# A change to a kernel

A Trainium2 kernel in Tile for eight cores. Each change is traced through the code before it is run; then its result is given, and at the end why.

## The inputs

From the reference program:

~~~python
kernel_name = 'mk_flamingo_gated_d1_seqx_r8_f89165'
~~~

The reference program's inputs, by name, type and shape, before any split over the cores:

~~~text
x: bfloat16 [4, 256, 128]
ctx_1024: bfloat16 [4, 512, 128]
g_xattn: bfloat16 [1]
g_ffn: bfloat16 [1]
L0_xattn_ln_g: bfloat16 [128]
L0_xattn_ln_b: bfloat16 [128]
L0_xattn_cln_g: bfloat16 [128]
L0_xattn_cln_b: bfloat16 [128]
L0_xattn_Wq: bfloat16 [128, 1024]
L0_xattn_Wkv: bfloat16 [128, 128]
L0_xattn_Wo: bfloat16 [1024, 128]
L0_xattn_Wff1: bfloat16 [128, 1024]
L0_xattn_Wff2: bfloat16 [512, 128]
L0_ffn_gate_w: bfloat16 [8, 128]
L0_ffn_correction_bias: bfloat16 [8]
L0_ffn_Wg: bfloat16 [8, 128, 64]
L0_ffn_Wu: bfloat16 [8, 128, 64]
L0_ffn_Wd: bfloat16 [8, 64, 128]
L0_ffn_Wg_s: bfloat16 [128, 64]
L0_ffn_Wu_s: bfloat16 [128, 64]
L0_ffn_Wd_s: bfloat16 [64, 128]
~~~

## The kernel

This version passes the check below.

~~~python
import concourse.tile as tile
from concourse import mybir, bass
F32 = mybir.dt.float32
F16 = mybir.dt.float16
BF = mybir.dt.bfloat16
AF = mybir.ActivationFunctionType
ALU = mybir.AluOpType
ET = mybir.EngineType
EPS = 1e-5
PAD = -1e30
DROP = -3e38
def input_shard_spec():
    return {
        "x": (("core_a", "core_b"), "hbm", None),
        "ctx_1024": (("core_a", "core_b"), None, None),
    }
def kernel(tc, ins, outs):
    nc = tc.nc
    P = 128
    V, A, G, PE = nc.vector, nc.scalar, nc.gpsimd, nc.tensor
    ins = {k: h[tuple(slice(None) for _ in h.shape)] for k, h in ins.items()}
    with tc.sbuf_pool(name="sb", bufs=1) as sb, tc.psum_pool(name="ps", bufs=1) as ps:
        def T(shape, dt, name):
            return sb.tile(shape, dt, name=name)
        def row(n):
            return ins[n].unsqueeze(0)
        with tc.manual_schedule(engines={ET.PE, ET.Activation, ET.DVE, ET.Pool, ET.SP}):
            def load(t, src):
                nc.sync.dma_start(out=t, in_=src)
            x = T([P, 128], BF, "x")
            load(x[:], ins["x"][0])
            ctx = T([P, 4, 128], BF, "ctx")
            ctxv = ins["ctx_1024"][0].rearrange("(p a) c -> p a c", a=4)
            load(ctx[:, 0:2, :], ctxv[:, 0:2, :])
            load(ctx[:, 2:4, :], ctxv[:, 2:4, :])
            wq = T([P, 1024], BF, "wq")
            load(wq[:], ins["L0_xattn_Wq"][:, :])
            gxr = T([2, P], BF, "gxr")
            load(gxr[0:1, :], row("L0_xattn_ln_g"))
            load(gxr[1:2, :], row("L0_xattn_ln_b"))
            gcr = T([2, P], BF, "gcr")
            load(gcr[0:1, :], row("L0_xattn_cln_g"))
            load(gcr[1:2, :], row("L0_xattn_cln_b"))
            wkv = T([P, 128], BF, "wkv")
            load(wkv[:], ins["L0_xattn_Wkv"][:, :])
            wff1 = T([P, 1024], BF, "wff1")
            load(wff1[:], ins["L0_xattn_Wff1"][:, :])
            misc = T([1, 10], BF, "misc")
            load(misc[:, 0:1], row("g_xattn"))
            load(misc[:, 1:2], row("g_ffn"))
            load(misc[:, 2:10], row("L0_ffn_correction_bias"))
            gw = T([8, 128], BF, "gw")
            load(gw[:], ins["L0_ffn_gate_w"][:, :])
            wob = T([P, 8, 128], BF, "wob")
            load(wob[:], ins["L0_xattn_Wo"].rearrange("(j p) c -> p j c", j=8))
            wff2 = T([P, 4, 128], BF, "wff2")
            load(wff2[:], ins["L0_xattn_Wff2"].rearrange("(p a) c -> p a c", a=4))
            wg = T([P, 8, 64], BF, "wg")
            load(wg[:], ins["L0_ffn_Wg"].rearrange("e h i -> h e i"))
            wu = T([P, 8, 64], BF, "wu")
            load(wu[:], ins["L0_ffn_Wu"].rearrange("e h i -> h e i"))
            wsh = T([P, 2, 64], BF, "wsh")
            load(wsh[:, 0, :], ins["L0_ffn_Wg_s"][:, :])
            load(wsh[:, 1, :], ins["L0_ffn_Wu_s"][:, :])
            wd = T([P, 4, 128], BF, "wd")
            load(wd[:], ins["L0_ffn_Wd"].rearrange("e i h -> (e i) h").rearrange("(p a) h -> p a h", a=4))
            wds = T([64, 128], BF, "wds")
            load(wds[:], ins["L0_ffn_Wd_s"][:, :])
            zero = T([P, 512], BF, "zero")
            V.memset(zero[:], 0.0)
            mhalf = T([P, 8], F32, "mhalf")
            V.memset(mhalf[:], -0.5)
            dum = T([P, 1], F32, "dum")
            A.activation(dum[:], mhalf[:, 0:1], AF.Exp)
            ident32 = T([P, P], F32, "ident32")
            G.memset(ident32[:], 1.0)
            G.affine_select(ident32[:], ident32[:], pattern=[[1, P]], compare_op=ALU.is_equal, fill=0.0, base=0, channel_multiplier=-1)
            ident = T([P, P], BF, "ident")
            V.tensor_copy(ident[:], ident32[:])
            ident16 = T([P, P], F16, "ident16")
            V.tensor_copy(ident16[:], ident32[:])
            ones1 = T([1, P], BF, "ones1")
            V.memset(ones1[:], 1.0)
            v1 = T([P, 4, 65], F16, "v1")
            V.memset(v1[:, :, 64:65], 1.0)
            def dummy(d_p, n, cols=512):
                for _ in range(n):
                    PE.matmul(d_p[:, 0:cols], lhsT=zero[:, 0:128], rhs=zero[:, 0:cols], start=True, stop=True)
            d_p = ps.tile([P, 512], F32, name="d_p", tag="proj")
            dummy(d_p, 8)
            st = T([P, 5, 6], F32, "st")
            mv = T([P, 5, 2], F32, "mv")
            vv = T([P, 5], F32, "vv")
            rr = T([P, 5], F32, "rr")
            xh = T([P, 128], F32, "xh")
            ch = T([P, 4, 128], F16, "ch")
            def stats(i, src):
                V.bn_stats(st[:, i, :], src)
                V.bn_aggr(mv[:, i, :], st[:, i, :])
            def rstd(lo, hi, mul, add):
                G.tensor_scalar(vv[:, lo:hi], mv[:, lo:hi, 1], mul, add, op0=ALU.mult, op1=ALU.add)
                G.tensor_tensor(rr[:, lo:hi], vv[:, lo:hi], mhalf[:, lo:hi], op=ALU.pow)
            def chat(a):
                V.tensor_scalar(ch[:, a, :], ctx[:, a, :], mv[:, a, 0:1], rr[:, a:a + 1], op0=ALU.subtract, op1=ALU.mult)
            stats(4, x[:])
            rstd(4, 5, 1.0 + EPS, EPS * EPS)
            stats(0, ctx[:, 0, :])
            stats(1, ctx[:, 1, :])
            rstd(0, 2, 1.0, EPS)
            V.tensor_scalar(xh[:], x[:], mv[:, 4, 0:1], rr[:, 4:5], op0=ALU.subtract, op1=ALU.mult)
            gx_p = ps.tile([P, 2], BF, name="gx_p", tag="sim", bufs=2)
            xT_p = ps.tile([P, P], F32, name="xT_p", tag="sim", bufs=2)
            PE.transpose(gx_p[:], gxr[:], ident[0:2, 0:2])
            PE.transpose(xT_p[:], xh[:], ident32[:])
            gx = T([P, 2], F32, "gx")
            A.copy(gx[:], gx_p[:])
            stats(2, ctx[:, 2, :])
            stats(3, ctx[:, 3, :])
            rstd(2, 4, 1.0, EPS)
            xhi = T([P, P], F16, "xhi")
            xn32 = T([P, P], F32, "xn32")
            xlo = T([P, P], F16, "xlo")
            A.activation(xhi[:], xT_p[:], AF.Identity, scale=gx[:, 0:1], bias=gx[:, 1:2])
            A.activation(xn32[:], xT_p[:], AF.Identity, scale=gx[:, 0:1], bias=gx[:, 1:2])
            G.tensor_tensor(xlo[:], xn32[:], xhi[:], op=ALU.subtract)
            chat(0)
            chat(1)
            qT = T([P, 8, P], F16, "qT")
            kT = T([P, 4, P], F16, "kT")
            cnT = T([P, 4, P], F16, "cnT")
            q_p = ps.tile([P, 8, P], F32, name="q_p", tag="sim", bufs=2)
            gc_p = ps.tile([P, 2], BF, name="gc_p", tag="av", bufs=2)
            cT_p = ps.tile([P, 4, P], F16, name="cT_p", tag="misc")
            k_p = ps.tile([P, 4, P], F32, name="k_p", tag="av", bufs=2)
            fg_p = ps.tile([P, 4, P], F32, name="fg_p", tag="av", bufs=2)
            gc = T([P, 2], F32, "gc")
            wk2 = T([P, 2, 64], BF, "wk2")
            wk2f = wk2[:].rearrange("p a b -> p (a b)")
            def qmm(lo, hi):
                for j in range(lo, hi):
                    PE.matmul(q_p[:, j, :], lhsT=wq[:, j * P:(j + 1) * P], rhs=xhi[:], start=True, stop=True)
            def ff1(f_p, half, xpart, first):
                for a in range(4):
                    wcol = wff1[:, half * 512 + a:half * 512 + 512:4]
                    PE.matmul(f_p[:, a, :], lhsT=wcol, rhs=xpart[:], start=(first and a == 0), stop=not first, skip_group_check=True)
            dummy(d_p, 1)
            PE.transpose(gc_p[:], gcr[:], ident[0:2, 0:2])
            A.copy(gc[:], gc_p[:])
            qmm(0, 2)
            PE.transpose(cT_p[:, 0, :], ch[:, 0, :], ident16[:])
            PE.transpose(cT_p[:, 1, :], ch[:, 1, :], ident16[:])
            qmm(2, 8)
            A.copy(wk2[:], wkv[:, 0:64].unsqueeze(1).broadcast_to([P, 2, 64]))
            V.tensor_scalar(cnT[:, 0:2, :], cT_p[:, 0:2, :], gc[:, 0:1], gc[:, 1:2], op0=ALU.mult, op1=ALU.add)
            PE.matmul(k_p[:, 0:2, :], lhsT=wk2f, rhs=cnT[:, 0:2, :], start=True, stop=True)
            A.copy(qT[:, 0:4, :], q_p[:, 0:4, :])
            A.copy(qT[:, 4:8, :], q_p[:, 4:8, :])
            chat(2)
            chat(3)
            ff1(fg_p, 1, xhi, True)
            V.tensor_copy(kT[:, 0:2, :], k_p[:, 0:2, :])
            PE.transpose(cT_p[:, 2, :], ch[:, 2, :], ident16[:])
            PE.transpose(cT_p[:, 3, :], ch[:, 3, :], ident16[:])
            ff1(fg_p, 1, xlo, False)
            th = T([P, 512], F32, "th")
            A.activation(th[:], fg_p[:].rearrange("p a t -> p (a t)"), AF.Tanh, scale=0.5)
            V.tensor_scalar(cnT[:, 2:4, :], cT_p[:, 2:4, :], gc[:, 0:1], gc[:, 1:2], op0=ALU.mult, op1=ALU.add)
            attn = T([P, 8, 128], F32, "attn")
            ahi = T([P, 8, 128], F16, "ahi")
            alo = T([P, 8, 128], F16, "alo")
            attnT = T([P, 5, 2, P], F16, "attnT")
            attnT32 = T([P, 3, P], F32, "attnT32")
            pt = T([P, 8, 2, 4, P], F16, "pt")
            rinv = T([P, 8, 2], F32, "rinv")
            proj = []
            def sim01(b):
                s_p = ps.tile([P, 2, 2, 2, P], F32, name="s_p", tag="sim", bufs=2)
                for kk in range(2):
                    for j in range(2):
                        for par in range(2):
                            PE.matmul(s_p[:, par, j, kk, :], lhsT=kT[64 * par:64 * par + 64, 2 * b + kk, :],
                                      rhs=qT[64 * par:64 * par + 64, j, :], start=True, stop=True)
                A.activation(pt[:, 0:2, :, 2 * b:2 * b + 2, :].rearrange("p j a k t -> p a j (k t)"),
                             s_p[:].rearrange("p a j k t -> p a j (k t)"), AF.Exp, scale=0.125)
            def sim(j):
                s_p = ps.tile([P, 2, 4, P], F32, name="s_p", tag="sim", bufs=2)
                for kb in range(4):
                    for par in range(2):
                        PE.matmul(s_p[:, par, kb, :], lhsT=kT[64 * par:64 * par + 64, kb, :],
                                  rhs=qT[64 * par:64 * par + 64, j, :], start=True, stop=True)
                A.activation(pt[:, j].rearrange("p a k t -> p (a k t)"), s_p[:].rearrange("p a k t -> p (a k t)"), AF.Exp, scale=0.125)
            def av(j):
                av_p = ps.tile([P, 2, 65], F32, name="av_p", tag="av" if j < 6 else "sim", bufs=2)
                for kb in range(4):
                    for h in range(2):
                        PE.matmul(av_p[:, h, :], lhsT=pt[:, j, h, kb, :], rhs=v1[:, kb, :],
                                  start=(kb == 0 and h == 0), stop=(kb == 3), skip_group_check=True)
                V.reciprocal(rinv[:, j, :], av_p[:, :, 64])
                V.tensor_tensor(attn[:, j].rearrange("p (h d) -> p h d", h=2), av_p[:, :, 0:64], rinv[:, j, :].unsqueeze(2).broadcast_to([P, 2, 64]), op=ALU.mult)
                if j < 5:
                    G.tensor_copy(ahi[:, j], attn[:, j])
                    G.tensor_tensor(alo[:, j], attn[:, j], ahi[:, j], op=ALU.subtract)
            def trans(j):
                if j < 5:
                    aT_p = ps.tile([P, 2, P], F16, name="aT_p", tag="misc")
                    PE.transpose(aT_p[:, 0, :], ahi[:, j, :], ident16[:])
                    PE.transpose(aT_p[:, 1, :], alo[:, j, :], ident16[:])
                    V.tensor_copy(attnT[:, j], aT_p[:])
                else:
                    aT32_p = ps.tile([P, P], F32, name="aT32_p", tag="av", bufs=2)
                    PE.transpose(aT32_p[:], attn[:, j, :], ident32[:])
                    V.tensor_copy(attnT32[:, j - 5], aT32_p[:])
            def oproj(j):
                if j < 5:
                    for h in range(2):
                        PE.matmul(proj[0][:], lhsT=attnT[:, j, h, :], rhs=wob[:, j, :], start=(j == 0 and h == 0), stop=False)
                else:
                    PE.matmul(proj[0][:], lhsT=attnT32[:, j - 5, :], rhs=wo[:, j - 5, :], start=False, stop=(j == 7))
            def ff2(f):
                for a in range(4):
                    PE.matmul(proj[0][:], lhsT=f[:, a * P:(a + 1) * P], rhs=wff2[:, a, :], start=False, stop=False)
            sim01(0)
            fu_p = ps.tile([P, 4, P], F32, name="fu_p", tag="proj")
            PE.matmul(k_p[:, 2:4, :], lhsT=wk2f, rhs=cnT[:, 2:4, :], start=True, stop=True)
            V.tensor_copy(kT[:, 2:4, :], k_p[:, 2:4, :])
            ff1(fu_p, 0, xhi, True)
            ff1(fu_p, 0, xlo, False)
            sim01(1)
            v_p = ps.tile([P, 4, 64], F32, name="v_p", tag="misc")
            for a in range(4):
                PE.matmul(v_p[:, a, :], lhsT=cnT[:, a, :], rhs=wkv[:, 64:128], start=True, stop=True)
            V.tensor_copy(v1[:, :, 0:64], v_p[:])
            sim(2)
            sg = T([P, 512], F32, "sg")
            ff32 = T([P, 512], F32, "ff32")
            V.scalar_tensor_tensor(sg[:], th[:], 1.0, fg_p[:].rearrange("p a t -> p (a t)"), op0=ALU.add, op1=ALU.mult)
            V.scalar_tensor_tensor(ff32[:], sg[:], 0.5, fu_p[:].rearrange("p a t -> p (a t)"), op0=ALU.mult, op1=ALU.mult)
            prm_p = ps.tile([P, 32], F32, name="prm_p", tag="misc")
            PE.matmul(prm_p[:, 0:10], lhsT=ones1[:], rhs=misc[:], start=True, stop=True)
            PE.matmul(prm_p[:, 10:18], lhsT=gw[:], rhs=ident[0:8, 0:8], start=True, stop=True)
            prm = T([P, 18], F32, "prm")
            V.tensor_copy(prm[:], prm_p[:, 0:18])
            avg = T([P, P], F32, "avg")
            G.memset(avg[:], 1.0 / 128)
            sim(3)
            av(0)
            av(1)
            ffhi = T([P, 512], F16, "ffhi")
            fflo = T([P, 512], F16, "fflo")
            tg = T([P, 2], F32, "tg")
            sim(4)
            A.activation(tg[:], prm[:, 0:2], AF.Tanh)
            gm_p = ps.tile([P, 8], F32, name="gm_p", tag="misc")
            PE.matmul(gm_p[:], lhsT=avg[:], rhs=prm[:, 10:18], start=True, stop=True)
            gwc = T([P, 8], F32, "gwc")
            V.tensor_tensor(gwc[:], prm[:, 17:9:-1], gm_p[:, ::-1], op=ALU.subtract)
            av(2)
            sim(5)
            wo = T([P, 3, 128], F32, "wo")
            trans(0)
            av(3)
            G.tensor_copy(ffhi[:], ff32[:])
            sim(6)
            proj.append(ps.tile([P, 128], F32, name="proj_p", tag="proj"))
            oproj(0)
            trans(1)
            av(4)
            G.tensor_copy(wo[:], wob[:, 5:8])
            G.tensor_tensor(fflo[:], ff32[:], ffhi[:], op=ALU.subtract)
            sim(7)
            A.activation(dum[:], mhalf[:, 0:1], AF.Sigmoid)
            oproj(1)
            trans(2)
            av(5)
            ff2(ffhi)
            trans(3)
            av(6)
            oproj(2)
            trans(5)
            oproj(3)
            trans(4)
            av(7)
            trans(6)
            oproj(5)
            oproj(4)
            ff2(fflo)
            oproj(6)
            trans(7)
            oproj(7)
            cbr = T([P, 8], F32, "cbr")
            G.tensor_copy(cbr[:], prm[:, 9:1:-1])
            tg25 = T([P, 1], F32, "tg25")
            G.tensor_scalar(tg25[:], tg[:, 1:2], 2.5, 0.0, op0=ALU.mult, op1=ALU.add)
            proj_p = proj[0]
            gs = T([P, 12], F32, "gs")
            G.memset(gs[:], PAD)
            m1 = T([P, 12], F32, "m1")
            G.memset(m1[:], PAD)
            sfc = T([P, 12], F32, "sfc")
            G.memset(sfc[:], PAD)
            m2 = T([P, 12], F32, "m2")
            G.memset(m2[:], PAD)
            x1 = T([P, 128], F32, "x1")
            V.scalar_tensor_tensor(x1[:], proj_p[:], tg[:, 0:1], x[:], op0=ALU.mult, op1=ALU.add)
            dt_p = ps.tile([P, 512], F32, name="dt_p", tag="sim", bufs=2)
            dummy(dt_p, 2)
            x1T_p = ps.tile([P, P], F32, name="x1T_p", tag="misc")
            PE.transpose(x1T_p[:], x1[:], ident32[:])
            st1 = T([P, 6], F32, "st1")
            mv1 = T([P, 2], F32, "mv1")
            V.bn_stats(st1[:], x1[:])
            V.bn_aggr(mv1[:], st1[:])
            x1T = T([P, P], F32, "x1T")
            V.tensor_copy(x1T[:], x1T_p[:])
            v1e = T([P, 1], F32, "v1e")
            r1 = T([P, 1], F32, "r1")
            G.tensor_scalar(v1e[:], mv1[:, 1:2], 1.0, EPS, op0=ALU.mult, op1=ALU.add)
            G.tensor_tensor(r1[:], v1e[:], mhalf[:, 0:1], op=ALU.pow)
            l_p = ps.tile([P, 8], F32, name="l_p", tag="proj")
            xs_p = ps.tile([64, 2, 128], F32, name="xs_p", tag="misc")
            dummy(dt_p, 2)
            PE.matmul(l_p[:], lhsT=x1T[:], rhs=gwc[:], start=True, stop=True)
            sco = T([P, 8], F32, "sco")
            A.activation(sco[:], l_p[:], AF.Sigmoid, scale=r1[:, 0:1])
            A.activation(dum[:], mhalf[:, 0:1], AF.Silu)
            for b in range(2):
                PE.matmul(xs_p[:, b, :], lhsT=ident32[:, b::2], rhs=x1[:], start=(b == 0), stop=False, skip_group_check=True)
            z = T([P, 128], BF, "z")
            V.tensor_scalar(z[:], x1[:], mv1[:, 0:1], r1[:, 0:1], op0=ALU.subtract, op1=ALU.mult)
            zT_p = ps.tile([P, P], BF, name="zT_p", tag="av", bufs=2)
            PE.transpose(zT_p[:], z[:], ident[:])
            dummy(dt_p, 2)
            sc = T([P, 8], F32, "sc")
            V.tensor_tensor(sc[:], sco[:], cbr[:], op=ALU.add)
            V.tensor_tensor(gs[:, 0:8].rearrange("p (g k) -> p g k", k=2), sc[:, 0::2].unsqueeze(2).broadcast_to([P, 4, 2]),
                            sc[:, 1::2].unsqueeze(2).broadcast_to([P, 4, 2]), op=ALU.add)
            V.max(m1[:, 0:8], gs[:])
            zT = T([P, P], BF, "zT")
            V.tensor_copy(zT[:], zT_p[:])
            gr = T([P, 12], F32, "gr")
            V.match_replace(gr[:], m1[:, 4:12], gs[:], DROP)
            V.scalar_tensor_tensor(sfc[:, 0:8], gr[:, 0:8], -1e38, sc[:], op0=ALU.is_gt, op1=ALU.mult)
            V.max(m2[:, 0:8], sfc[:])
            sr = T([P, 12], F32, "sr")
            V.match_replace(sr[:], m2[:, 4:12], sfc[:], DROP)
            w = T([P, 8, 16], BF, "w")
            ws = T([P, 1], F32, "ws")
            V.scalar_tensor_tensor(w[:, ::-1, :], sr[:, 0:8].unsqueeze(2).broadcast_to([P, 8, 16]), -1e38, sco[:].unsqueeze(2).broadcast_to([P, 8, 16]), op0=ALU.is_gt, op1=ALU.mult, accum_out=ws[:])
            g_p = ps.tile([P, 4, P], F32, name="g_p", tag="sim", bufs=2)
            u_p = ps.tile([P, 4, P], F32, name="u_p", tag="proj")
            sh_p = ps.tile([64, 2, P], F32, name="sh_p", tag="av", bufs=2)
            wgf = wg[:].rearrange("p e i -> p (e i)")
            wuf = wu[:].rearrange("p e i -> p (e i)")
            for a in range(4):
                PE.matmul(g_p[:, a, :], lhsT=wgf[:, a::4], rhs=zT[:], start=True, stop=True)
            for a in range(4):
                PE.matmul(u_p[:, a, :], lhsT=wuf[:, a::4], rhs=zT[:], start=True, stop=True)
            for k in range(2):
                PE.matmul(sh_p[:, k, :], lhsT=wsh[:, k, :], rhs=zT[:], start=True, stop=True)
            si = [T([P, 2, P], BF, "si0"), T([P, 2, P], BF, "si1")]
            for h in range(2):
                A.activation(si[h][:], g_p[:, 2 * h:2 * h + 2], AF.Silu)
            ssi = T([64, P], F32, "ssi")
            A.activation(ssi[:], sh_p[:, 0, :], AF.Silu)
            sus = T([64, P], F32, "sus")
            A.mul(sus[:], sh_p[:, 1, :], tg[0:64, 1:2])
            shh = T([64, P], BF, "shh")
            G.tensor_tensor(shh[:], ssi[:], sus[:], op=ALU.mult)
            hu = [T([P, 2, P], BF, "hu0"), T([P, 2, P], BF, "hu1")]
            for h in range(2):
                V.tensor_tensor(hu[h][:], si[h][:], u_p[:, 2 * h:2 * h + 2], op=ALU.mult)
            cw_p = ps.tile([P, P], F32, name="cw_p", tag="av", bufs=2)
            PE.matmul(cw_p[:], lhsT=w[:].rearrange("p e i -> p (e i)"), rhs=ident[:], start=True, stop=True)
            ws_p = ps.tile([64, 2], F32, name="ws_p", tag="av", bufs=2)
            for b in range(2):
                PE.matmul(ws_p[:, b:b + 1], lhsT=ident32[:, b::2], rhs=ws[:], start=True, stop=True)
            for b in range(2):
                PE.matmul(xs_p[:, b, :], lhsT=shh[:, b::2], rhs=wds[:], start=False, stop=(b == 1), skip_group_check=True)
            dummy(dt_p, 2)
            xs = T([64, 2, 128], F32, "xs")
            A.copy(xs[:], xs_p[:])
            wse = T([64, 2], F32, "wse")
            V.tensor_scalar(wse[:], ws_p[:], 1.0 / 16, 1e-20, op0=ALU.mult, op1=ALU.add)
            rn = T([64, 2], F32, "rn")
            hw = [T([P, 2, P], BF, "hw0"), T([P, 2, P], BF, "hw1")]
            V.tensor_tensor(hw[0][:], hu[0][:], cw_p[:].unsqueeze(1).broadcast_to([P, 2, P]), op=ALU.mult)
            V.tensor_tensor(hw[1][:], hu[1][:], cw_p[:].unsqueeze(1).broadcast_to([P, 2, P]), op=ALU.mult)
            V.reciprocal(wse[:], wse[:])
            G.tensor_tensor(rn[:], wse[:], tg25[0:64, 0:1].broadcast_to([64, 2]), op=ALU.mult)
            ro_p = ps.tile([64, 2, 512], F32, name="ro_p", tag="sim", bufs=2)
            for h in range(2):
                for b in range(2):
                    for a in range(2):
                        PE.matmul(ro_p[:, b, 0:128], lhsT=hw[h][:, a, b::2], rhs=wd[:, 2 * h + a, :], start=(h == 0 and a == 0), stop=(h == 1 and a == 1), skip_group_check=True)
            x2 = T([64, 2, 128], BF, "x2")
            for b in range(2):
                V.scalar_tensor_tensor(x2[:, b, :], ro_p[:, b, 0:128], rn[:, b:b + 1], xs[:, b, :], op0=ALU.mult, op1=ALU.add)
        every = T([64, 8, 256], BF, "every")
        with tc.collective(replica_groups=[list(range(8))], shared_outs=[every[:]], sems=1) as cc:
            (recv,) = cc.sems
            n = cc.remote_dma_broadcast_einops(every[:], x2[:].rearrange("p b c -> p (b c)"), remote_sem=recv, repeat="R p f -> S p R f")
            cc.wait_inc(recv, n, acquire=[every[:]])
        nc.sync.dma_start(out=outs[0][:, :, :].flatten_outer_dims().rearrange("(r p b) c -> p r (b c)", r=8, p=64), in_=every[:])
~~~

## The check

Each version is built for the chip and then run in the instruction-level simulator with its race detector on. The run must end, and the outputs must be finite and agree with the reference within bounds. A version can fail by a data race, a semaphore race, a deadlock, NaN or inf, wrong values, a read of memory that it has not written, or a refusal by the build. The simulator fills memory that was never written with NaN and refuses most reads of bytes that still belong to an earlier tile. Tile gives a tile its slot at its first write; tiles of one tag take their slots in the order in which the code first writes them, while other ready work may be reordered; a deadlock over slots is found when the kernel is built.

## Change 1, to the kernel above

~~~diff
--- before.py
+++ after.py
@@ -94,19 +94,24 @@
             rr = T([P, 5], F32, "rr")
             xh = T([P, 128], F32, "xh")
             ch = T([P, 4, 128], F16, "ch")
-            def stats(i, src):
-                V.bn_stats(st[:, i, :], src)
-                V.bn_aggr(mv[:, i, :], st[:, i, :])
             def rstd(lo, hi, mul, add):
                 G.tensor_scalar(vv[:, lo:hi], mv[:, lo:hi, 1], mul, add, op0=ALU.mult, op1=ALU.add)
                 G.tensor_tensor(rr[:, lo:hi], vv[:, lo:hi], mhalf[:, lo:hi], op=ALU.pow)
             def chat(a):
                 V.tensor_scalar(ch[:, a, :], ctx[:, a, :], mv[:, a, 0:1], rr[:, a:a + 1], op0=ALU.subtract, op1=ALU.mult)
-            stats(4, x[:])
+            def bn(i, src):
+                V.bn_stats(st[:, i, :], src)
+            def aggr(i):
+                V.bn_aggr(mv[:, i, :], st[:, i, :])
+            bn(4, x[:])
+            aggr(4)
             rstd(4, 5, 1.0 + EPS, EPS * EPS)
-            stats(0, ctx[:, 0, :])
-            stats(1, ctx[:, 1, :])
+            bn(0, ctx[:, 0, :])
+            bn(1, ctx[:, 1, :])
+            aggr(0)
+            aggr(1)
             rstd(0, 2, 1.0, EPS)
+            bn(2, ctx[:, 2, :])
             V.tensor_scalar(xh[:], x[:], mv[:, 4, 0:1], rr[:, 4:5], op0=ALU.subtract, op1=ALU.mult)
             gx_p = ps.tile([P, 2], BF, name="gx_p", tag="sim", bufs=2)
             xT_p = ps.tile([P, P], F32, name="xT_p", tag="sim", bufs=2)
@@ -114,14 +119,14 @@
             PE.transpose(xT_p[:], xh[:], ident32[:])
             gx = T([P, 2], F32, "gx")
             A.copy(gx[:], gx_p[:])
-            stats(2, ctx[:, 2, :])
-            stats(3, ctx[:, 3, :])
+            bn(3, ctx[:, 3, :])
+            aggr(2)
+            aggr(3)
             rstd(2, 4, 1.0, EPS)
             xhi = T([P, P], F16, "xhi")
             xn32 = T([P, P], F32, "xn32")
             xlo = T([P, P], F16, "xlo")
             A.activation(xhi[:], xT_p[:], AF.Identity, scale=gx[:, 0:1], bias=gx[:, 1:2])
-            A.activation(xn32[:], xT_p[:], AF.Identity, scale=gx[:, 0:1], bias=gx[:, 1:2])
             G.tensor_tensor(xlo[:], xn32[:], xhi[:], op=ALU.subtract)
             chat(0)
             chat(1)
@@ -147,23 +152,23 @@
             PE.transpose(gc_p[:], gcr[:], ident[0:2, 0:2])
             A.copy(gc[:], gc_p[:])
             qmm(0, 2)
+            A.copy(wk2[:], wkv[:, 0:64].unsqueeze(1).broadcast_to([P, 2, 64]))
+            A.copy(qT[:, 0:2, :], q_p[:, 0:2, :])
             PE.transpose(cT_p[:, 0, :], ch[:, 0, :], ident16[:])
             PE.transpose(cT_p[:, 1, :], ch[:, 1, :], ident16[:])
             qmm(2, 8)
-            A.copy(wk2[:], wkv[:, 0:64].unsqueeze(1).broadcast_to([P, 2, 64]))
             V.tensor_scalar(cnT[:, 0:2, :], cT_p[:, 0:2, :], gc[:, 0:1], gc[:, 1:2], op0=ALU.mult, op1=ALU.add)
             PE.matmul(k_p[:, 0:2, :], lhsT=wk2f, rhs=cnT[:, 0:2, :], start=True, stop=True)
-            A.copy(qT[:, 0:4, :], q_p[:, 0:4, :])
-            A.copy(qT[:, 4:8, :], q_p[:, 4:8, :])
+            A.activation(xn32[:], xT_p[:], AF.Identity, scale=gx[:, 0:1], bias=gx[:, 1:2])
+            A.copy(kT[:, 1, :], k_p[:, 1, :])
+            A.copy(qT[:, 2:4, :], q_p[:, 2:4, :])
             chat(2)
             chat(3)
             ff1(fg_p, 1, xhi, True)
-            V.tensor_copy(kT[:, 0:2, :], k_p[:, 0:2, :])
+            V.tensor_copy(kT[:, 0, :], k_p[:, 0, :])
             PE.transpose(cT_p[:, 2, :], ch[:, 2, :], ident16[:])
             PE.transpose(cT_p[:, 3, :], ch[:, 3, :], ident16[:])
             ff1(fg_p, 1, xlo, False)
-            th = T([P, 512], F32, "th")
-            A.activation(th[:], fg_p[:].rearrange("p a t -> p (a t)"), AF.Tanh, scale=0.5)
             V.tensor_scalar(cnT[:, 2:4, :], cT_p[:, 2:4, :], gc[:, 0:1], gc[:, 1:2], op0=ALU.mult, op1=ALU.add)
             attn = T([P, 8, 128], F32, "attn")
             ahi = T([P, 8, 128], F16, "ahi")
@@ -213,15 +218,18 @@
             def oproj(j):
                 if j < 5:
                     for h in range(2):
-                        PE.matmul(proj[0][:], lhsT=attnT[:, j, h, :], rhs=wob[:, j, :], start=(j == 0 and h == 0), stop=False)
+                        PE.matmul(proj[0][:], lhsT=attnT[:, j, h, :], rhs=wob[:, j, :], start=False, stop=False)
                 else:
                     PE.matmul(proj[0][:], lhsT=attnT32[:, j - 5, :], rhs=wo[:, j - 5, :], start=False, stop=(j == 7))
-            def ff2(f):
+            def ff2(f, first):
                 for a in range(4):
-                    PE.matmul(proj[0][:], lhsT=f[:, a * P:(a + 1) * P], rhs=wff2[:, a, :], start=False, stop=False)
+                    PE.matmul(proj[0][:], lhsT=f[:, a * P:(a + 1) * P], rhs=wff2[:, a, :], start=(first and a == 0), stop=False)
             sim01(0)
+            th = T([P, 512], F32, "th")
+            A.activation(th[:], fg_p[:].rearrange("p a t -> p (a t)"), AF.Tanh, scale=0.5)
             fu_p = ps.tile([P, 4, P], F32, name="fu_p", tag="proj")
             PE.matmul(k_p[:, 2:4, :], lhsT=wk2f, rhs=cnT[:, 2:4, :], start=True, stop=True)
+            V.tensor_copy(qT[:, 4:8, :], q_p[:, 4:8, :])
             V.tensor_copy(kT[:, 2:4, :], k_p[:, 2:4, :])
             ff1(fu_p, 0, xhi, True)
             ff1(fu_p, 0, xlo, False)
@@ -229,12 +237,16 @@
             v_p = ps.tile([P, 4, 64], F32, name="v_p", tag="misc")
             for a in range(4):
                 PE.matmul(v_p[:, a, :], lhsT=cnT[:, a, :], rhs=wkv[:, 64:128], start=True, stop=True)
-            V.tensor_copy(v1[:, :, 0:64], v_p[:])
-            sim(2)
             sg = T([P, 512], F32, "sg")
             ff32 = T([P, 512], F32, "ff32")
             V.scalar_tensor_tensor(sg[:], th[:], 1.0, fg_p[:].rearrange("p a t -> p (a t)"), op0=ALU.add, op1=ALU.mult)
             V.scalar_tensor_tensor(ff32[:], sg[:], 0.5, fu_p[:].rearrange("p a t -> p (a t)"), op0=ALU.mult, op1=ALU.mult)
+            ffhi = T([P, 512], F16, "ffhi")
+            fflo = T([P, 512], F16, "fflo")
+            G.tensor_copy(ffhi[:], ff32[:])
+            G.tensor_tensor(fflo[:], ff32[:], ffhi[:], op=ALU.subtract)
+            V.tensor_copy(v1[:, :, 0:64], v_p[:])
+            sim(2)
             prm_p = ps.tile([P, 32], F32, name="prm_p", tag="misc")
             PE.matmul(prm_p[:, 0:10], lhsT=ones1[:], rhs=misc[:], start=True, stop=True)
             PE.matmul(prm_p[:, 10:18], lhsT=gw[:], rhs=ident[0:8, 0:8], start=True, stop=True)
@@ -245,45 +257,41 @@
             sim(3)
             av(0)
             av(1)
-            ffhi = T([P, 512], F16, "ffhi")
-            fflo = T([P, 512], F16, "fflo")
             tg = T([P, 2], F32, "tg")
             sim(4)
-            A.activation(tg[:], prm[:, 0:2], AF.Tanh)
             gm_p = ps.tile([P, 8], F32, name="gm_p", tag="misc")
             PE.matmul(gm_p[:], lhsT=avg[:], rhs=prm[:, 10:18], start=True, stop=True)
             gwc = T([P, 8], F32, "gwc")
             V.tensor_tensor(gwc[:], prm[:, 17:9:-1], gm_p[:, ::-1], op=ALU.subtract)
+            proj.append(ps.tile([P, 128], F32, name="proj_p", tag="proj"))
+            ff2(ffhi, True)
             av(2)
+            wo = T([P, 3, 128], F32, "wo")
+            G.tensor_copy(wo[:], wob[:, 5:8])
             sim(5)
-            wo = T([P, 3, 128], F32, "wo")
+            ff2(fflo, False)
             trans(0)
             av(3)
-            G.tensor_copy(ffhi[:], ff32[:])
             sim(6)
-            proj.append(ps.tile([P, 128], F32, name="proj_p", tag="proj"))
             oproj(0)
             trans(1)
             av(4)
-            G.tensor_copy(wo[:], wob[:, 5:8])
-            G.tensor_tensor(fflo[:], ff32[:], ffhi[:], op=ALU.subtract)
             sim(7)
             A.activation(dum[:], mhalf[:, 0:1], AF.Sigmoid)
+            A.activation(tg[:], prm[:, 0:2], AF.Tanh)
             oproj(1)
             trans(2)
             av(5)
-            ff2(ffhi)
+            oproj(2)
             trans(3)
             av(6)
-            oproj(2)
             trans(5)
             oproj(3)
+            av(7)
             trans(4)
-            av(7)
             trans(6)
             oproj(5)
             oproj(4)
-            ff2(fflo)
             oproj(6)
             trans(7)
             oproj(7)
@@ -347,7 +355,7 @@
             ws = T([P, 1], F32, "ws")
             V.scalar_tensor_tensor(w[:, ::-1, :], sr[:, 0:8].unsqueeze(2).broadcast_to([P, 8, 16]), -1e38, sco[:].unsqueeze(2).broadcast_to([P, 8, 16]), op0=ALU.is_gt, op1=ALU.mult, accum_out=ws[:])
             g_p = ps.tile([P, 4, P], F32, name="g_p", tag="sim", bufs=2)
-            u_p = ps.tile([P, 4, P], F32, name="u_p", tag="proj")
+            u_p = ps.tile([P, 4, P], BF, name="u_p", tag="proj")
             sh_p = ps.tile([64, 2, P], F32, name="sh_p", tag="av", bufs=2)
             wgf = wg[:].rearrange("p e i -> p (e i)")
             wuf = wu[:].rearrange("p e i -> p (e i)")
@@ -369,7 +377,7 @@
             hu = [T([P, 2, P], BF, "hu0"), T([P, 2, P], BF, "hu1")]
             for h in range(2):
                 V.tensor_tensor(hu[h][:], si[h][:], u_p[:, 2 * h:2 * h + 2], op=ALU.mult)
-            cw_p = ps.tile([P, P], F32, name="cw_p", tag="av", bufs=2)
+            cw_p = ps.tile([P, P], BF, name="cw_p", tag="av", bufs=2)
             PE.matmul(cw_p[:], lhsT=w[:].rearrange("p e i -> p (e i)"), rhs=ident[:], start=True, stop=True)
             ws_p = ps.tile([64, 2], F32, name="ws_p", tag="av", bufs=2)
             for b in range(2):
@@ -380,10 +388,10 @@
             xs = T([64, 2, 128], F32, "xs")
             A.copy(xs[:], xs_p[:])
             wse = T([64, 2], F32, "wse")
-            V.tensor_scalar(wse[:], ws_p[:], 1.0 / 16, 1e-20, op0=ALU.mult, op1=ALU.add)
             rn = T([64, 2], F32, "rn")
             hw = [T([P, 2, P], BF, "hw0"), T([P, 2, P], BF, "hw1")]
             V.tensor_tensor(hw[0][:], hu[0][:], cw_p[:].unsqueeze(1).broadcast_to([P, 2, P]), op=ALU.mult)
+            V.tensor_scalar(wse[:], ws_p[:], 1.0 / 16, 1e-20, op0=ALU.mult, op1=ALU.add)
             V.tensor_tensor(hw[1][:], hu[1][:], cw_p[:].unsqueeze(1).broadcast_to([P, 2, P]), op=ALU.mult)
             V.reciprocal(wse[:], wse[:])
             G.tensor_tensor(rn[:], wse[:], tg25[0:64, 0:1].broadcast_to([64, 2]), op=ALU.mult)
~~~

### Trace

1. The diff, hunk by hunk:
   - `stats` is split into `bn` and `aggr`, with slice 2's `bn` placed earlier; touches `st`, `mv`.
   - Slices 2 and 3: `bn(3)`, `aggr(2)`, `aggr(3)`, then `rstd(2, 4, ...)`. The activation writing `xn32` is removed here, while the Pool subtraction into `xlo` stays.
   - `wk2` copy moved up; `qT` copied as 0:2 and 2:4 on ScalarE, with 4:8 later on VectorE; `kT[:, 1]` on ScalarE and `kT[:, 0]` on VectorE; the `xn32` activation put after the first `k_p` matmul; `th` moved past `sim01(0)`.
   - `oproj` always uses `start=False`; `ff2` gets `first`; `proj_p` (tag "proj") is opened earlier.
   - `ffhi`, `fflo`, `v1`, `wo` and `tg` lines moved; order of `oproj`, `trans` and `av` altered.
   - `u_p` (tag "proj") and `cw_p` (tag "av") change from F32 to BF.
   - `wse` affine placed between the two `hw` multiplies.

2. Statistics. Does every `mv` slice have its source first? `bn(4, x[:])`, `aggr(4)`, then `rstd(4, 5, ...)`. For slices 0 and 1, both `bn` calls precede `aggr(0)`, `aggr(1)` and `rstd(0, 2, 1.0, EPS)`. For slice 2, `bn(2, ...)` precedes `aggr(2)`, and slice 3 likewise. `st[:, i, :]` has one region per i, so no slice overwrites another. `chat(2)` comes after `rstd(2, 4, 1.0, EPS)`. Closed.

3. The `xn32` move. The new order of statements is: `xn32 = T([P, P], F32, "xn32")`; `A.activation(xhi[:], xT_p[:], ...)`; `G.tensor_tensor(xlo[:], xn32[:], xhi[:], op=ALU.subtract)`; `chat(0)`; `chat(1)`; and so on through `qmm(2, 8)` and the first `k_p` matmul; only then `A.activation(xn32[:], xT_p[:], ...)`. Who writes `xn32` before the Pool subtraction?
   - The tile comes from a pool with `bufs=1` under its own name and is declared once, outside any loop. The `tile()` call writes no bytes.
   - The only line that writes `xn32` is that single activation. There is no memset of it and no DMA into it.
   - Dependencies follow access history in statement order. At the subtraction that history holds no write, so no read-after-write edge exists. The later activation is ordered after the read as a write-after-read.
   - Thus the subtraction reads 128 columns of fp32 on 128 partitions that nobody has written. The slot is given at the first write, which comes afterwards, so the tile does not even own bytes at the read.

   Could the scheduler swap the two? The recorded order is read first, write second, so a reordering that honours it cannot place the write ahead. The finding stands on every schedule: a read of memory never written. If the read went through, NaN would enter `xlo`, then `ff1(fg_p, 1, xlo, False)`, `th`, `ff32` and `proj_p`.

4. The sim slots around that move. `gx_p` and `xT_p` take the two slots, `q_p` takes the one `gx_p` releases after `A.copy(gx[:], gx_p[:])`, and `s_p` of `sim01(0)` takes `xT_p`'s. The last reader of `xT_p` is now the `xn32` activation. It stands before `sim01(0)` in the code and waits only for `xT_p`, `gx` and the earlier Pool read, not for `s_p`. No cycle.

5. `qT` and `kT`. `sim01(0)` uses j = 0, 1, par = 0, 1 and kk = 0, 1. It needs `qT[:, 0:2]` from the copy after `qmm(0, 2)`, `kT[:, 0]` from VectorE and `kT[:, 1]` from ScalarE, all written earlier. `sim(2)` and `sim(3)` use `qT[:, 2:4]`; `sim(4)` to `sim(7)` use `qT[:, 4:8]`, copied by `V.tensor_copy(qT[:, 4:8, :], q_p[:, 4:8, :])`. `sim01(1)`'s `s_p` needs `q_p`'s slot, and that last copy stands before it. On VectorE it waits on nothing that `sim01(1)` produces. ScalarE's `qT[:, 0:2]` read lies in `q_p`'s first bank, which PE still writes in `qmm(2, 8)` (j = 2, 3); Tile serializes two engines on one bank of one tensor. Closed.

6. `th` after `sim01(0)`. `fg_p` is complete after `ff1(fg_p, 1, xlo, False)`, and `sg` reads `th` later. Tag "av" holds `k_p` and `fg_p` until `av(0)`. `k_p`'s last read is `kT[:, 2:4]` and `fg_p`'s is `sg`, both earlier in the code than `av(0)`. Closed.

7. `proj_p`. Tag "proj" has one slot: `d_p`, `fu_p`, `proj_p`, `l_p`, `u_p`. `fu_p`'s last read is the `ff32` line, ahead of `ff2(ffhi, True)`. The first matmul is now a = 0 of `ff2(ffhi, True)` with `start=True`; a = 1..3, `ff2(fflo, False)` and all `oproj` calls use `start=False`, and j = 7 stops. By the Trainium skill's PSUM page the first clears the bank's bits and the rest add. `oproj(0)` comes after both `ff2` calls. Counts: `oproj` runs once each for j = 0, 1, 2, 3, 5, 4, 6, 7, with `trans(j)` before each. `wo` is written before `oproj(5)`. Closed.

8. Slots for `trans(5)` and `av(7)`. `av(6)` and `av(7)` use tag "sim"; `sim(6)` and `sim(7)` are consumed by their `Exp` before reuse. `trans(4)` after `av(7)` takes "misc", freed when VectorE copies `trans(3)`'s tile. `tg` now follows `sim(7)` but precedes its first reader `tg25`. Closed.

9. `u_p` and `cw_p` in BF. `PE.matmul(u_p[:, a, :], ...)` and `PE.matmul(cw_p[:], ...)` are ordinary matmuls, not transposes. The Trainium skill's PSUM page states fp32 output for a trn2 matmul, with transposes the exception. A refusal by the build is therefore possible here. Whether the builder enforces that dtype is not printed.

10. `wse`. The affine writes `wse` from `ws_p` before `V.reciprocal(wse[:], wse[:])`, and `rn` follows. Closed.

11. Ranking. The read of `xn32` ahead of its only write is certain on every schedule, and it comes far earlier in the code than `u_p`. The bf16 matmul output is a second fault that could pre-empt it as a refusal if the builder checks the dtype. The forecast is a read of never-written memory at `xlo`, with a build refusal as the main alternative.

Verdict before the run: it reads memory that it has not written, or goes out of bounds (chance of passing: 2 in 100).

### Result

The version was refused by the build.

~~~text
AssertionError: matmul output must be fp32 out.dtype=bfloat16
~~~

## Trying a fix

Step 9 found it: `u_p` and `cw_p` are BF outputs of ordinary matmuls, and the message wants fp32 but names only `out.dtype=bfloat16`. Both dtypes return to F32. Step 3's unwritten `xn32` remains hidden; the Pool subtraction must follow the delayed activation.

~~~diff
--- before.py
+++ after.py
@@ -128,5 +128,4 @@
             xlo = T([P, P], F16, "xlo")
             A.activation(xhi[:], xT_p[:], AF.Identity, scale=gx[:, 0:1], bias=gx[:, 1:2])
-            G.tensor_tensor(xlo[:], xn32[:], xhi[:], op=ALU.subtract)
             chat(0)
             chat(1)
@@ -161,4 +160,5 @@
             PE.matmul(k_p[:, 0:2, :], lhsT=wk2f, rhs=cnT[:, 0:2, :], start=True, stop=True)
             A.activation(xn32[:], xT_p[:], AF.Identity, scale=gx[:, 0:1], bias=gx[:, 1:2])
+            G.tensor_tensor(xlo[:], xn32[:], xhi[:], op=ALU.subtract)
             A.copy(kT[:, 1, :], k_p[:, 1, :])
             A.copy(qT[:, 2:4, :], q_p[:, 2:4, :])
@@ -356,5 +356,5 @@
             V.scalar_tensor_tensor(w[:, ::-1, :], sr[:, 0:8].unsqueeze(2).broadcast_to([P, 8, 16]), -1e38, sco[:].unsqueeze(2).broadcast_to([P, 8, 16]), op0=ALU.is_gt, op1=ALU.mult, accum_out=ws[:])
             g_p = ps.tile([P, 4, P], F32, name="g_p", tag="sim", bufs=2)
-            u_p = ps.tile([P, 4, P], BF, name="u_p", tag="proj")
+            u_p = ps.tile([P, 4, P], F32, name="u_p", tag="proj")
             sh_p = ps.tile([64, 2, P], F32, name="sh_p", tag="av", bufs=2)
             wgf = wg[:].rearrange("p e i -> p (e i)")
@@ -378,5 +378,5 @@
             for h in range(2):
                 V.tensor_tensor(hu[h][:], si[h][:], u_p[:, 2 * h:2 * h + 2], op=ALU.mult)
-            cw_p = ps.tile([P, P], BF, name="cw_p", tag="av", bufs=2)
+            cw_p = ps.tile([P, P], F32, name="cw_p", tag="av", bufs=2)
             PE.matmul(cw_p[:], lhsT=w[:].rearrange("p e i -> p (e i)"), rhs=ident[:], start=True, stop=True)
             ws_p = ps.tile([64, 2], F32, name="ws_p", tag="av", bufs=2)
~~~

Both matmuls now write F32; `u_p` fills 2 KiB, one bank, as `fu_p` does in the same tag. `xn32` is written before its read, and `xlo` is written before `ff1(fg_p, 1, xlo, False)`. The subtraction waits only for ScalarE work that needs no `xlo`, so no cycle arises. The remaining risk is a fault in the reordered slots or in the mixed order of projection groups, which the build refusal would have hidden. Chance of passing: 90 in 100.

The patched version passed the check.

The run confirms that the two F32 outputs and the moved `xlo` subtraction together pass the check; the patched version was not run on a chip. The patch cures the fault for the check. It gives up the BF dtype of `u_p` and `cw_p` and keeps the late `xn32` activation. No hunk was tested alone. `cw_p` could likely keep BF through `PE.transpose` of the bf16 tile `w` instead.

## Why change 1 failed

The rule is that an ordinary matmul on trn2 writes fp32 to PSUM, and only a transpose writes its input dtype. It comes from the message's first half and the Trainium skill's page on PSUM. Before the change both tiles were F32, which protected the same matmul lines. The `u_p` matmuls are traced first, so they likely raised the assertion; `cw_p` breaks the same rule, though it was not run alone.

On a chip. The build refuses this version, so no program exists and nothing reaches a chip.

The trace in hindsight. Step 9 named the cause, then closed with "Whether the builder enforces that dtype is not printed", and step 11 ranked the `xn32` read first because it comes "far earlier in the code than `u_p`". Position in the code does not order those two faults: this refusal comes while the kernel is built, and a read of unwritten memory shows in the simulator once a built program runs. The check's text says each version is built and then run, and the skill page states the dtype limit, so the illegal operand should have outranked a fault of the run.

Step 3's fault is real by the code, but no run showed it: the refusal came before any simulation, and the patched version has the read after the write.

To carry over. When a change alters the dtype of a PSUM tile, check whether a matmul or a transpose writes it: on trn2 a matmul output must be fp32. Rank an operand the build can refuse above a fault that only a run can show, wherever each stands in the code.
